# A change to a kernel

A Trainium2 kernel in Tile. Each change is traced through the code before it is run; then its result is given, and at the end why.

## The inputs

From the reference program:

~~~python
kernel_name = 'mk_macaron_d1_jaxref_r4_2dcbd9'
~~~

The reference program's inputs, by name, type and shape:

~~~text
L0_attn_x: float32 [8, 512, 512]
L0_attn_Wq: float32 [512, 1024]
L0_attn_Wk: float32 [512, 256]
L0_attn_Wv: float32 [512, 128]
L0_attn_Wo: float32 [512, 512]
L0_attn_lq1: float32 [16, 32]
L0_attn_lq2: float32 [16, 32]
L0_attn_lk1: float32 [16, 32]
L0_attn_lk2: float32 [16, 32]
L0_attn_rms_w: float32 [32]
L0_ffn_router_w: float32 [512, 16]
L0_ffn_router_b: float32 [16]
L0_ffn_expert_w: float32 [512, 512]
L0_ffn_expert_b: float32 [512]
~~~

## The kernel

This version passes the check below. Parts that the changes do not touch are left out, as marked.

~~~python
from contextlib import ExitStack
import concourse.bass as bass
import concourse.tile as tile
from concourse import mybir
from concourse._compat import with_exitstack
from concourse.masks import make_identity
F32 = mybir.dt.float32
I32 = mybir.dt.int32
AF = mybir.ActivationFunctionType
ALU = mybir.AluOpType
AX = mybir.AxisListType
PSUM = bass.MemoryType.PSUM
P = 128
B, S, E = 8, 512, 512
NT = B * S // P
TPB = S // P
EC = E // P
H, KVH, D = 16, 4, 32
R = H // KVH
NEXP = 16
TOPK = B * S // NEXP
LAM_INIT = 0.8 - 0.6 * 1.0
LN_EPS = 1e-5
RMS_EPS = 1e-8
BIG = 1e30
C_COSQ, C_SINQ, C_COSK, C_SINK = 0, S, 2 * S, 3 * S
C_SWAP = 4 * S
C_BLK = C_SWAP + P
C_LOW = C_BLK + P
C_SEG = C_LOW + P
C_ALL = C_SEG + B
@with_exitstack
def macaron_kernel(
    ctx: ExitStack,
    tc: tile.TileContext,
    x: bass.AP,
    wq: bass.AP,
    wk: bass.AP,
    wv: bass.AP,
    wo: bass.AP,
    lq1: bass.AP,
    lq2: bass.AP,
    lk1: bass.AP,
    lk2: bass.AP,
    rms_w: bass.AP,
    router_w: bass.AP,
    router_b: bass.AP,
    expert_w: bass.AP,
    expert_b: bass.AP,
    consts: bass.AP,
    out: bass.AP,
):
    nc = tc.nc
    xt = x.rearrange("b (i p) e -> b p i e", p=P)
    outt = out.rearrange("b (i p) e -> b p i e", p=P)
    keep = ctx.enter_context(tc.tile_pool(name="keep", bufs=1))
# ... lines 57 to 105 stand in the diff
    neglam = keep.tile([P, H], F32, name="neglam")
    with tc.tile_pool(name="prep", bufs=1) as prep:
        sums = []
        for n, (a, c) in enumerate(((lq1, lk1), (lq2, lk2))):
            ta = prep.tile([P, H, D], F32, name=f"lqt{n}", tag=f"lqt{n}")
            tb = prep.tile([P, H, D], F32, name=f"lkt{n}", tag=f"lkt{n}")
            nc.gpsimd.dma_start(ta, a.partition_broadcast(P))
            nc.gpsimd.dma_start(tb, c.partition_broadcast(P))
            nc.vector.tensor_mul(ta, ta, tb)
            s = prep.tile([P, H], F32, name=f"lsum{n}", tag=f"lsum{n}")
            nc.vector.tensor_reduce(s, ta, AX.X, ALU.add)
            nc.scalar.activation(s, s, AF.Exp)
            sums.append(s)
# ... lines 119 to 125 stand in the diff
            st = pool.tile([P, 6], F32, name=f"st_{tag}_{i}", tag="st")
            nc.vector.bn_stats(st, x_sb[b][:, i, :])
            nc.vector.bn_aggr(mv[:, i, :], st)
        rstd = pool.tile([P, TPB], F32, name=f"rstd_{tag}", tag="rstd")
        nc.scalar.activation(rstd, mv[:, :, 1], AF.Sqrt, bias=ln_eps)
        nc.vector.reciprocal(rstd, rstd)
        return mv, rstd
    def ffn(f: int, last: bool):
        with tc.tile_pool(name=f"ffn_y{f}", bufs=1) as yp, tc.tile_pool(
            name=f"ffn_w{f}", bufs=2
# ... lines 136 to 141 stand in the diff
                mv, rstd = layernorm_stats(wp, b, f"f{f}_{b}")
                for i in range(TPB):
                    n = b * TPB + i
                    xn = wp.tile([P, E], F32, name=f"xn{f}_{n}", tag="xn")
                    nc.vector.tensor_scalar(
                        xn, x_sb[b][:, i, :], mv[:, i, 0:1], rstd[:, i : i + 1],
                        ALU.subtract, ALU.mult,
                    )
                    tp = pt.tile([P, EC, P], F32, name=f"tp{f}_{n}", tag="tp")
                    for c in range(EC):
                        nc.tensor.transpose(tp[:, c, :], xn[:, c * P : (c + 1) * P], ident)
                    xnT = wp.tile([P, EC, P], F32, name=f"xnT{f}_{n}", tag="xnT")
                    nc.scalar.copy(xnT, tp)
                    yps = py.tile([P, E], F32, name=f"yps{f}_{n}", tag="yps")
                    for c in range(EC):
                        nc.tensor.matmul(
                            lg[:, n, :], xnT[:, c, :], rw_sb[:, c, :],
                            start=(c == 0), stop=(c == EC - 1),
                        )
                    for c in range(EC):
                        nc.tensor.matmul(
                            yps, xnT[:, c, :], we_sb[:, c, :],
                            start=(c == 0), stop=(c == EC - 1),
                        )
                    nc.vector.tensor_add(y_sb[b][:, i, :], yps, eb_sb)
            l_sb = yp.tile([P, NT, NEXP], F32, name=f"l{f}", tag="l")
            nc.vector.tensor_tensor(
                l_sb, lg, rb_sb.unsqueeze(1).to_broadcast([P, NT, NEXP]), ALU.add
            )
            mx = yp.tile([P, NT], F32, name=f"mx{f}", tag="mx")
            nc.vector.tensor_reduce(mx, l_sb, AX.X, ALU.max)
            nc.vector.tensor_tensor(
                l_sb, l_sb, mx.unsqueeze(2).to_broadcast([P, NT, NEXP]), ALU.subtract
            )
            nc.scalar.activation(l_sb, l_sb, AF.Exp)
            sm = yp.tile([P, NT], F32, name=f"sm{f}", tag="sm")
            nc.vector.tensor_reduce(sm, l_sb, AX.X, ALU.add)
            nc.vector.reciprocal(sm, sm)
            pr = yp.tile([P, TPB, B, NEXP], F32, name=f"pr{f}", tag="pr")
            nc.vector.tensor_tensor(
                pr.rearrange("p i b n -> p b i n"),
                l_sb.rearrange("p (b i) n -> p b i n", i=TPB),
                sm.rearrange("p (b i) -> p b i", i=TPB).unsqueeze(3).to_broadcast(
                    [P, B, TPB, NEXP]
                ),
                ALU.mult,
            )
            tp = pt.tile([P, TPB, P], F32, name=f"tps{f}", tag="tp")
            for i in range(TPB):
                nc.tensor.transpose(
                    tp[:, i, :], pr[:, i].rearrange("p b n -> p (b n)"), ident
                )
            st = yp.tile([P, S], F32, name=f"sT{f}", tag="sT")
            nc.vector.tensor_copy(st, tp.rearrange("p i t -> p (i t)"))
            thr = yp.tile([P, 1], I32, name=f"thr{f}", tag="thr")
            nc.vector.memset(thr, 0)
            gt = yp.tile([P, S], F32, name=f"gt{f}", tag="gt")
            for bit in range(29, -1, -1):
                cand = wp.tile([P, 1], I32, name=f"cand{f}_{bit}", tag="cand")
                nc.vector.tensor_scalar(cand, thr, 1 << bit, None, ALU.bitwise_or)
                cnt = wp.tile([P, 1], F32, name=f"cnt{f}_{bit}", tag="cnt")
                nc.vector.tensor_scalar(
                    gt, st, cand.bitcast(F32), None, ALU.is_ge, ALU.add, accum_out=cnt
                )
                tot = p1.tile([P, 1], F32, name=f"tot{f}_{bit}", tag="tot")
                nc.tensor.matmul(tot, blk, cnt, start=True, stop=True)
                ge = wp.tile([P, 1], I32, name=f"ge{f}_{bit}", tag="ge")
                nc.vector.tensor_scalar(ge, tot, TOPK - 0.5, None, ALU.is_ge)
                nc.vector.scalar_tensor_tensor(
                    thr, ge, bit, thr, ALU.logical_shift_left, ALU.bitwise_or
                )
            tf = thr.bitcast(F32)
            cg = yp.tile([P, 1], F32, name=f"cg{f}", tag="cg")
            ce = yp.tile([P, 1], F32, name=f"ce{f}", tag="ce")
            eq = yp.tile([P, S], F32, name=f"eq{f}", tag="eq")
            nc.vector.tensor_scalar(gt, st, tf, None, ALU.is_gt, ALU.add, accum_out=cg)
            nc.vector.tensor_scalar(eq, st, tf, None, ALU.is_equal, ALU.add, accum_out=ce)
            tot = p1.tile([P, 1], F32, name=f"tote{f}", tag="tot")
            nc.tensor.matmul(tot, blk, cg, start=True, stop=False)
            nc.tensor.matmul(tot, low, ce, start=False, stop=True)
            need = yp.tile([P, 1], F32, name=f"need{f}", tag="need")
            nc.vector.tensor_scalar(need, tot, -1.0, float(TOPK), ALU.mult, ALU.add)
            rank = yp.tile([P, S], F32, name=f"rank{f}", tag="rank")
            nc.vector.tensor_tensor_scan(rank, eq, eq, 0.0, ALU.add, ALU.max)
            nc.vector.scalar_tensor_tensor(eq, rank, need, eq, ALU.is_le, ALU.mult)
            nc.vector.tensor_add(gt, gt, eq)
            nc.vector.tensor_mul(gt, gt, st)
            cps = p1.tile([P, TPB, B], F32, name=f"cps{f}", tag="tot")
            for i in range(TPB):
                nc.tensor.matmul(
                    cps[:, i, :], gt[:, i * P : (i + 1) * P], seg, start=True, stop=True
                )
            wt = yp.tile([P, TPB, B], F32, name=f"wt{f}", tag="wt")
            nc.vector.tensor_scalar(wt, cps, 0.5, None, ALU.mult)
            for b in range(B):
                for i in range(TPB):
                    nc.vector.scalar_tensor_tensor(
                        x_sb[b][:, i, :], y_sb[b][:, i, :], wt[:, i, b : b + 1],
                        x_sb[b][:, i, :], ALU.mult, ALU.add,
                    )
                if last:
# ... lines 243 to 453 stand in the diff
_OUT = ((B, S, E), "float32")
def _constants():
    import numpy as np
    c = np.zeros((P, C_ALL), np.float32)
    p = np.arange(P)
    theta = (1.0 / np.float32(10000.0) ** (np.arange(0, 2 * D, 2, dtype=np.float32) / np.float32(2 * D))).astype(np.float32)
    ang = np.arange(S, dtype=np.float32)[None, :] * theta[(p % (2 * D)) // 2][:, None]
    cos, sin = np.cos(ang), np.sin(ang)
    sin = np.where(p % 2 == 0, -1.0, 1.0)[:, None].astype(np.float32) * sin
    neg = np.float32(-1.0 / np.sqrt(D))
    c[:, C_COSQ : C_COSQ + S], c[:, C_SINQ : C_SINQ + S] = neg * cos, neg * sin
    c[:, C_COSK : C_COSK + S], c[:, C_SINK : C_SINK + S] = cos, sin
    c[p, C_SWAP + (p ^ 1)] = 1.0
    same = p[:, None] % NEXP == p[None, :] % NEXP
    c[:, C_BLK : C_BLK + P] = same
    c[:, C_LOW : C_LOW + P] = same & (p[:, None] // NEXP < p[None, :] // NEXP)
    c[p, C_SEG + p // NEXP] = 1.0
    return c
def kernel(**inputs):
    import numpy as np
    import concourse.bacc as bacc
    from concourse.bass_utils import run_bass_kernel_spmd
    a = {n: np.asarray(v) for n, v in inputs.items()}
    wq = a["L0_attn_Wq"].reshape(E, 2, 2, R, 2 * D).transpose(0, 1, 3, 2, 4).reshape(E, 2 * H * D)
    wo = a["L0_attn_Wo"].reshape(KVH, R, D, E).transpose(1, 0, 2, 3).reshape(E, E)
    arrays = {
        "x": a["L0_attn_x"],
        "wq": wq,
        "wk": a["L0_attn_Wk"],
        "wv": a["L0_attn_Wv"],
        "wo": wo,
        "lq1": a["L0_attn_lq1"],
        "lq2": a["L0_attn_lq2"],
        "lk1": a["L0_attn_lk1"],
        "lk2": a["L0_attn_lk2"],
        "rms_w": a["L0_attn_rms_w"],
        "router_w": a["L0_ffn_router_w"],
        "router_b": a["L0_ffn_router_b"],
        "expert_w": a["L0_ffn_expert_w"],
        "expert_b": a["L0_ffn_expert_b"],
        "consts": _constants(),
    }
    arrays = {f"in_{n}_dram": np.ascontiguousarray(v) for n, v in arrays.items()}
    nc = bacc.Bacc("TRN2", target_bir_lowering=False, num_devices=1)
    args = [
        nc.dram_tensor(n, v.shape, mybir.dt.from_np(v.dtype), kind="ExternalInput").ap()
        for n, v in arrays.items()
    ]
    args.append(
# ... lines 503 to 508 left out
~~~

## The check

Each version is built for the chip and then run in the instruction-level simulator with its race detector on. The run must end, and the outputs must be finite and agree with the reference within bounds. A version can fail by a data race, a semaphore race, a deadlock, NaN or inf, wrong values, a read of memory that it has not written, or a refusal by the build. The simulator fills memory that was never written with NaN and refuses most reads of bytes that still belong to an earlier tile. Tile gives a tile its slot at its first write; tiles of one tag take their slots in the order in which the code first writes them, while other ready work may be reordered; a deadlock over slots is found when the kernel is built.

## Change 1, to the kernel above

~~~diff
--- before.py
+++ after.py
@@ -57,49 +57,46 @@
     x_sb = [keep.tile([P, TPB, E], F32, name=f"x{b}", tag=f"x{b}") for b in range(B)]
     for b in range(B):
         (nc.sync if b % 2 == 0 else nc.scalar).dma_start(x_sb[b], xt[b])
-    we_sb = keep.tile([P, EC, E], F32, name="we_sb")
     rw_sb = keep.tile([P, EC, NEXP], F32, name="rw_sb")
-    eb_sb = keep.tile([P, E], F32, name="eb_sb")
     rb_sb = keep.tile([P, NEXP], F32, name="rb_sb")
     nc.gpsimd.dma_start(rw_sb, router_w.rearrange("(c p) n -> p c n", p=P))
-    nc.gpsimd.dma_start(we_sb, expert_w.rearrange("(c p) n -> p c n", p=P))
-    nc.gpsimd.dma_start(eb_sb, expert_b.partition_broadcast(P))
     nc.gpsimd.dma_start(rb_sb, router_b.partition_broadcast(P))
-    cst = keep.tile([P, C_ALL], F32, name="cst")
-    nc.gpsimd.dma_start(cst, consts)
-    cosq, sinq = cst[:, C_COSQ : C_COSQ + S], cst[:, C_SINQ : C_SINQ + S]
-    cosk, sink = cst[:, C_COSK : C_COSK + S], cst[:, C_SINK : C_SINK + S]
-    swap = cst[:, C_SWAP : C_SWAP + P]
-    blk = cst[:, C_BLK : C_BLK + P]
-    low = cst[:, C_LOW : C_LOW + P]
-    seg = cst[:, C_SEG : C_SEG + B]
+    cst = keep.tile([P, C_BLK - C_COSK], F32, name="cst")
+    nc.gpsimd.dma_start(cst, consts[:, C_COSK:C_BLK])
+    cosk, sink = cst[:, :S], cst[:, S : 2 * S]
+    swap = cst[:, C_SWAP - C_COSK : C_SWAP - C_COSK + P]
     ident = keep.tile([P, P], F32, name="ident")
     make_identity(nc, ident)
     mpos = keep.tile([P, S], F32, name="mpos")
-    mneg = keep.tile([P, S], F32, name="mneg")
-    for m, fill in ((mpos, BIG), (mneg, -BIG)):
-        nc.gpsimd.memset(m, 0.0)
+    nc.gpsimd.memset(mpos, 0.0)
+    nc.gpsimd.affine_select(
+        out=mpos, in_=mpos, compare_op=ALU.is_ge, fill=BIG, base=S - P, pattern=[[-1, S]],
+        channel_multiplier=1,
+    )
+    hsum = keep.tile([P, 4], F32, name="hsum")
+    nc.gpsimd.memset(hsum, 1.0 / D)
+    for base, mult in ((0, 1), (D - 1, -1)):
         nc.gpsimd.affine_select(
-            out=m,
-            in_=m,
-            compare_op=ALU.is_ge,
-            fill=fill,
-            base=S - P,
-            pattern=[[-1, S]],
-            channel_multiplier=1,
+            out=hsum, in_=hsum, compare_op=ALU.is_ge, fill=0.0, base=base,
+            pattern=[[-D * mult, 4]], channel_multiplier=mult,
         )
+    mhalf = keep.tile([P, 2 * H], F32, name="mhalf")
+    nc.gpsimd.memset(mhalf, -0.5)
     ln_eps = keep.tile([P, 1], F32, name="ln_eps")
     nc.gpsimd.memset(ln_eps, LN_EPS)
-    rms_eps = keep.tile([P, 1], F32, name="rms_eps")
-    nc.gpsimd.memset(rms_eps, RMS_EPS)
     wq_sb = keep.tile([P, EC, 2 * H * D], F32, name="wq_sb")
     wk_sb = keep.tile([P, EC, 2 * KVH * D], F32, name="wk_sb")
     wv_sb = keep.tile([P, EC, KVH * D], F32, name="wv_sb")
-    wo_sb = keep.tile([P, R, E], F32, name="wo_sb")
+    wo_sb = keep.tile([P, 2, 2, E], F32, name="wo_sb")
     nc.gpsimd.dma_start(wk_sb, wk.rearrange("(c p) n -> p c n", p=P))
     nc.gpsimd.dma_start(wv_sb, wv.rearrange("(c p) n -> p c n", p=P))
     nc.gpsimd.dma_start(wq_sb, wq.rearrange("(c p) n -> p c n", p=P))
-    nc.gpsimd.dma_start(wo_sb, wo.rearrange("(r p) n -> p r n", p=P))
+    wo_v = wo.rearrange("(rh rl gp par d) n -> par rh d gp rl n", rh=2, rl=2, gp=2, par=2)
+    for par in range(2):
+        for rh in range(2):
+            p0 = (2 * par + rh) * D
+            for gp in range(2):
+                nc.sync.dma_start(wo_sb[p0 : p0 + D, gp], wo_v[par, rh, :, gp])
     rms_sb = keep.tile([P, 1], F32, name="rms_sb")
     for g in range(KVH):
         nc.gpsimd.dma_start(rms_sb[g * D : (g + 1) * D, :], rms_w.rearrange("(d o) -> d o", o=1))
@@ -119,7 +116,8 @@
         nc.vector.tensor_sub(neglam, sums[1], sums[0])
         nc.vector.tensor_scalar_add(neglam, neglam, -LAM_INIT)
         nc.vector.tensor_scalar(rms_sb, rms_sb, 1.0 - LAM_INIT, None, ALU.mult)
-        nc.vector.tensor_scalar(wo_sb, wo_sb, rms_sb, None, ALU.mult)
+        wo_f = wo_sb.rearrange("p a b n -> p (a b n)")
+        nc.vector.tensor_scalar(wo_f, wo_f, rms_sb, None, ALU.mult)
     def layernorm_stats(pool, b, tag):
         mv = pool.tile([P, TPB, 2], F32, name=f"mv_{tag}", tag="mv")
         for i in range(TPB):
@@ -136,6 +134,14 @@
         ) as wp, tc.tile_pool(name=f"ffn_t{f}", bufs=2, space=PSUM) as pt, tc.tile_pool(
             name=f"ffn_p{f}", bufs=3, space=PSUM
         ) as py, tc.tile_pool(name=f"ffn_1{f}", bufs=1, space=PSUM) as p1:
+            we_sb = yp.tile([P, EC, E], F32, name=f"we{f}", tag="we")
+            eb_sb = yp.tile([P, E], F32, name=f"eb{f}", tag="eb")
+            nc.sync.dma_start(we_sb, expert_w.rearrange("(c p) n -> p c n", p=P))
+            nc.sync.dma_start(eb_sb, expert_b.partition_broadcast(P))
+            sel = yp.tile([P, C_ALL - C_BLK], F32, name=f"sel{f}", tag="sel")
+            nc.sync.dma_start(sel, consts[:, C_BLK:])
+            blk, low = sel[:, :P], sel[:, P : 2 * P]
+            seg = sel[:, C_SEG - C_BLK : C_SEG - C_BLK + B]
             y_sb = [yp.tile([P, TPB, E], F32, name=f"y{f}_{b}", tag=f"y{b}") for b in range(B)]
             lg = p1.tile([P, NT, NEXP], F32, name=f"lg{f}", tag="lg")
             for b in range(B):
@@ -243,211 +249,452 @@
                     (nc.sync if b % 2 == 0 else nc.scalar).dma_start(outt[b], x_sb[b])
     def attention():
         with tc.tile_pool(name="at", bufs=2) as ap, tc.tile_pool(
-            name="at_sc", bufs=2, space=PSUM
-        ) as psc, tc.tile_pool(name="at_t", bufs=3, space=PSUM) as pt, tc.tile_pool(
-            name="at_av", bufs=1, space=PSUM
-        ) as pav:
-            def bank(name):
-                return pt.tile([P, 4, P], F32, name=name, tag="t")
-            def load_tokens(b):
-                mv, rstd = layernorm_stats(ap, b, f"a{b}")
-                hT = ap.tile([P, EC, S], F32, name=f"hT{b}", tag="hT", bufs=1)
+            name="at_sc", bufs=1, space=PSUM
+        ) as psc, tc.tile_pool(name="at_t", bufs=1, space=PSUM) as pt, tc.tile_pool(
+            name="at_m", bufs=2, space=PSUM
+        ) as pm, tc.manual_schedule():
+            QSCALE = -1.0 / float(D) ** 0.5
+            def misc(name):
+                return pm.tile([P, S], F32, name=name, tag="m")
+            def norm_chain(b, st):
+                st["mv"] = ap.tile([P, TPB, 2], F32, name=f"mv{b}", tag="mv")
+                rstd = ap.tile([P, TPB], F32, name=f"rstd{b}", tag="rstd")
+                nmr = ap.tile([P, TPB], F32, name=f"nmr{b}", tag="nmr")
+                st["hT"] = ap.tile([P, EC, S], F32, name=f"hT{b}", tag="hT", bufs=1)
+                mv = st["mv"]
+                def stats(i):
+                    s6 = ap.tile([P, 6], F32, name=f"s6_{b}_{i}", tag="s6")
+                    nc.vector.bn_stats(s6, x_sb[b][:, i, :])
+                    nc.vector.bn_aggr(mv[:, i, :], s6)
+                def scale():
+                    nc.gpsimd.tensor_scalar(rstd, mv[:, :, 1], LN_EPS, None, ALU.add)
+                    nc.gpsimd.tensor_tensor(rstd, rstd, mhalf[:, :TPB], ALU.pow)
+                    nc.gpsimd.tensor_tensor(nmr, mv[:, :, 0], rstd, ALU.mult)
+                    nc.gpsimd.tensor_scalar(nmr, nmr, -1.0, None, ALU.mult)
+                hs = {}
+                def apply(i):
+                    hs[i] = ap.tile([P, E], F32, name=f"h{b}_{i}", tag="h", bufs=1)
+                    nc.gpsimd.tensor_scalar(
+                        hs[i], x_sb[b][:, i, :], rstd[:, i : i + 1], nmr[:, i : i + 1],
+                        ALU.mult, ALU.add,
+                    )
+                ps = {}
+                def turn_pe(i):
+                    ps[i] = misc(f"htp{b}_{i}")
+                    for c in range(EC):
+                        nc.tensor.transpose(
+                            ps[i][:, c * P : (c + 1) * P], hs[i][:, c * P : (c + 1) * P], ident
+                        )
+                def turn_act(i):
+                    nc.scalar.copy(
+                        st["hT"][:, :, i * P : (i + 1) * P],
+                        ps[i].rearrange("p (c t) -> p c t", c=EC),
+                    )
                 for i in range(TPB):
-                    h = ap.tile([P, E], F32, name=f"h{b}_{i}", tag="h")
-                    nc.vector.tensor_scalar(
-                        h, x_sb[b][:, i, :], mv[:, i, 0:1], rstd[:, i : i + 1],
-                        ALU.subtract, ALU.mult,
-                    )
-                    tp = bank(f"htp{b}_{i}")
-                    for c in range(EC):
-                        nc.tensor.transpose(tp[:, c, :], h[:, c * P : (c + 1) * P], ident)
-                    nc.scalar.copy(hT[:, :, i * P : (i + 1) * P], tp)
-                vps = bank(f"vps{b}")
+                    yield dict(DVE=lambda i=i: stats(i), cost=0.8)
+                yield dict(POOL=lambda: (scale(), apply(0)), cost=1.0)
                 for i in range(TPB):
+                    yield dict(
+                        PE=lambda i=i: turn_pe(i), ACT=lambda i=i: turn_act(i),
+                        POOL=(lambda i=i: apply(i + 1)) if i + 1 < TPB else None, cost=1.0,
+                    )
+            def value_chain(b, st):
+                v = ap.tile([P, TPB, KVH * D], F32, name=f"v{b}", tag="v")
+                st["v"] = v
+                ps = {}
+                def pe(h):
+                    ps[h] = misc(f"vps{b}_{h}")
+                    for ii in range(2):
+                        i = 2 * h + ii
+                        for c in range(EC):
+                            nc.tensor.matmul(
+                                ps[h][:, ii * P : (ii + 1) * P],
+                                st["hT"][:, c, i * P : (i + 1) * P], wv_sb[:, c, :],
+                                start=(c == 0), stop=(c == EC - 1),
+                            )
+                def act(h):
+                    nc.scalar.copy(
+                        v[:, 2 * h : 2 * h + 2, :].rearrange("p i d -> p (i d)"),
+                        ps[h][:, : 2 * P],
+                    )
+                for h in range(2):
+                    yield dict(PE=lambda h=h: pe(h), ACT=lambda h=h: act(h), cost=2.0)
+            def rope_chain(b, gp, n, st):
+                name = f"r{b}_{gp}_{n}"
+                c0 = gp * P if n == 0 else (gp * R + n - 1) * P
+                w = wk_sb if n == 0 else wq_sb
+                t = {}
+                def a_pe():
+                    t["ps"] = misc(f"{name}_ps")
                     for c in range(EC):
                         nc.tensor.matmul(
-                            vps[:, i, :], hT[:, c, i * P : (i + 1) * P], wv_sb[:, c, :],
+                            t["ps"], w[:, c, c0 : c0 + P], st["hT"][:, c, :],
                             start=(c == 0), stop=(c == EC - 1),
                         )
-                v = ap.tile([P, TPB, KVH * D], F32, name=f"v{b}", tag="v")
-                nc.scalar.copy(v, vps)
-                return hT, v
-            def rope(hT, w, cos, sin, name, tag, bufs):
-                ps = bank(f"{name}_ps").rearrange("p a t -> p (a t)")
-                for c in range(EC):
-                    nc.tensor.matmul(
-                        ps, w[:, c, :], hT[:, c, :], start=(c == 0), stop=(c == EC - 1)
-                    )
-                raw = ap.tile([P, S], F32, name=f"{name}_raw", tag="raw")
-                nc.scalar.copy(raw, ps)
-                sw = bank(f"{name}_sw").rearrange("p a t -> p (a t)")
-                nc.tensor.matmul(sw, swap, raw, start=True, stop=True)
-                o = ap.tile([P, S], F32, name=name, tag=tag, bufs=bufs)
-                nc.vector.tensor_mul(o, sw, sin)
-                nc.gpsimd.tensor_mul(raw, raw, cos)
-                nc.vector.tensor_add(o, o, raw)
-                return o
-            def project(b, gp, hT):
-                k = rope(hT, wk_sb[:, :, gp * P : (gp + 1) * P], cosk, sink, f"k{b}_{gp}", "k", 3)
-                q = []
-                for r in range(R):
-                    n = gp * R + r
-                    q.append(
-                        rope(hT, wq_sb[:, :, n * P : (n + 1) * P], cosq, sinq,
-                             f"q{b}_{gp}_{r}", "q", 9)
-                    )
-                return k, q
+                def a_act():
+                    t["raw"] = ap.tile([P, S], F32, name=f"{name}_raw", tag="raw")
+                    nc.scalar.activation(
+                        t["raw"], t["ps"], AF.Copy, scale=1.0 if n == 0 else QSCALE
+                    )
+                def b_pe():
+                    t["sw"] = misc(f"{name}_sw")
+                    nc.tensor.matmul(t["sw"], swap, t["raw"], start=True, stop=True)
+                def b_pool():
+                    t["rc"] = ap.tile([P, S], F32, name=f"{name}_rc", tag="rc")
+                    nc.gpsimd.tensor_mul(t["rc"], t["raw"], cosk)
+                def b_dve():
+                    o = ap.tile([P, S], F32, name=name, tag=f"kq{n}")
+                    st["kq"][gp][n] = o
+                    nc.vector.tensor_mul(o, t["sw"], sink)
+                def c_dve():
+                    o = st["kq"][gp][n]
+                    nc.vector.tensor_add(o, o, t["rc"])
+                yield dict(PE=a_pe, ACT=a_act, cost=3.5)
+                yield dict(PE=b_pe, POOL=b_pool, DVE=b_dve, cost=1.2)
+                yield dict(DVE=c_dve, cost=0.6)
+            def finish_chain(b, i, st):
+                name = f"f{b}_{i}"
+                aT = st["aT"][:, i]
+                t = {}
+                def a_pool():
+                    t["sq"] = ap.tile([P, 4, P], F32, name=f"{name}_sq", tag="sq", bufs=1)
+                    nc.gpsimd.tensor_mul(t["sq"], aT, aT)
+                    t["u"] = ap.tile([P, H], F32, name=f"{name}_u", tag="u")
+                    z2 = st["z2"][:, i * H : (i + 1) * H]
+                    nc.gpsimd.tensor_tensor(t["u"], z2, z2, ALU.mult)
+                def b_pe():
+                    t["ss"] = misc(f"{name}_ss")
+                    for c in range(4):
+                        nc.tensor.matmul(
+                            t["ss"][:, c * 4 : (c + 1) * 4], t["sq"][:, c, :], hsum,
+                            start=True, stop=True,
+                        )
+                def b_dve():
+                    nc.vector.scalar_tensor_tensor(
+                        t["u"], t["u"], RMS_EPS, t["ss"][:, :H], ALU.mult, ALU.add
+                    )
+                def b_pool():
+                    nc.gpsimd.tensor_tensor(t["u"], t["u"], mhalf[:, :H], ALU.pow)
+                    t["ux"] = ap.tile([P, 4, P], F32, name=f"{name}_ux", tag="sq", bufs=1)
+                    nc.gpsimd.tensor_copy(
+                        t["ux"].rearrange("p c (h d) -> p (c h) d", d=D),
+                        t["u"].unsqueeze(2).to_broadcast([P, H, D]),
+                    )
+                def c_pe():
+                    t["f"] = misc(f"{name}_f")
+                    for c in range(4):
+                        nc.tensor.transpose(
+                            t["f"][:, c * P : (c + 1) * P],
+                            t["ux"][:, c, :], ident,
+                        )
+                def c_dve():
+                    t["an"] = ap.tile([P, 4, P], F32, name=f"{name}_an", tag="sq", bufs=1)
+                    nc.vector.tensor_tensor(
+                        t["an"], aT, t["f"].rearrange("p (c q) -> p c q", c=4), ALU.mult
+                    )
+                def d_pe():
+                    t["o"] = misc(f"{name}_o")
+                    for c in range(4):
+                        nc.tensor.matmul(
+                            t["o"], t["an"][:, c, :], wo_sb[:, c // 2, c % 2, :],
+                            start=(c == 0), stop=(c == 3),
+                        )
+                def d_dve():
+                    nc.vector.tensor_add(x_sb[b][:, i, :], x_sb[b][:, i, :], t["o"])
+                yield dict(POOL=a_pool, cost=0.5)
+                yield dict(PE=b_pe, DVE=b_dve, POOL=b_pool, cost=1.0)
+                yield dict(PE=c_pe, DVE=c_dve, cost=1.0)
+                yield dict(PE=d_pe, DVE=d_dve, cost=3.5)
             def scores(u):
-                b, gp, i, par, r, k, q = (u[x] for x in ("b", "gp", "i", "par", "r", "k", "q"))
-                name = f"{b}_{gp}_{i}_{par}_{r}"
-                n = (i + 1) * P
-                sc = psc.tile([P, 2, S], F32, name=f"sc{name}", tag="sc")
-                e = ap.tile([P, 2, S], F32, name=f"e{name}", tag="e", bufs=3)
-                nb = ap.tile([P, 2], F32, name=f"nb{name}", tag="nb", bufs=4)
-                z = ap.tile([P, 2], F32, name=f"z{name}", tag="z", bufs=4)
-                for a in range(2):
-                    d0 = (2 * par + a) * D
-                    nc.tensor.matmul(
-                        sc[:, a, :n], q[r][d0 : d0 + D, i * P : (i + 1) * P],
-                        k[d0 : d0 + D, :n], start=True, stop=True,
-                    )
-                for a in range(2):
-                    nc.vector.tensor_tensor_reduce(
-                        out=e[:, a, :n], in0=sc[:, a, :n], in1=mpos[:, S - n :],
-                        scale=1.0, scalar=3e38, op0=ALU.add, op1=ALU.min,
-                        accum_out=nb[:, a : a + 1],
-                    )
-                    nc.scalar.activation(
-                        e[:, a, :n], e[:, a, :n], AF.Exp, bias=nb[:, a : a + 1], scale=-1.0,
-                        accum_out=z[:, a : a + 1],
-                    )
-                u.update(name=name, n=n, e=e, z=z)
+                i, n, nr, r0 = u["i"], u["n"], u["nr"], u["r0"]
+                kq = u["st"]["kq"][u["gp"]]
+                u["sc"] = [
+                    psc.tile([P, S], F32, name=f"sc{u['id']}_{j}", tag=f"sc{j}")
+                    for j in range(4)
+                ]
+                for r in range(nr):
+                    for j in range(4):
+                        nc.tensor.matmul(
+                            u["sc"][j][:, r * n : (r + 1) * n],
+                            kq[1 + r0 + r][j * D : (j + 1) * D, i * P : (i + 1) * P],
+                            kq[0][j * D : (j + 1) * D, :n], start=True, stop=True,
+                        )
+            def energies(u, js):
+                n, nr = u["n"], u["nr"]
+                if js[0] == 0:
+                    u["e"] = ap.tile([P, 4, S], F32, name=f"e{u['id']}", tag="e")
+                    u["nb"] = ap.tile([P, 4 * R], F32, name=f"nb{u['id']}", tag="nb")
+                    u["z"] = ap.tile([P, 4 * R], F32, name=f"z{u['id']}", tag="z")
+                for j in js:
+                    for r in range(nr):
+                        c = j * nr + r
+                        nc.vector.tensor_tensor_reduce(
+                            out=u["e"][:, j, r * n : (r + 1) * n],
+                            in0=u["sc"][j][:, r * n : (r + 1) * n], in1=mpos[:, S - n :],
+                            scale=1.0, scalar=3e38, op0=ALU.add, op1=ALU.min,
+                            accum_out=u["nb"][:, c : c + 1],
+                        )
+            def exps(u):
+                n, nr = u["n"], u["nr"]
+                for j in range(4):
+                    for r in range(nr):
+                        c = j * nr + r
+                        e = u["e"][:, j, r * n : (r + 1) * n]
+                        nc.scalar.activation(
+                            e, e, AF.Exp, bias=u["nb"][:, c : c + 1], scale=-1.0,
+                            accum_out=u["z"][:, c : c + 1],
+                        )
+            def factors(u):
+                nr = u["nr"]
+                u["rz"] = ap.tile([P, 4 * R], F32, name=f"rz{u['id']}", tag="rz")
+                nc.vector.reciprocal(u["rz"][:, : 4 * nr], u["z"][:, : 4 * nr])
+                u["nrz"] = ap.tile([P, 2, R], F32, name=f"nrz{u['id']}", tag="nrz")
+                rz0 = u["rz"][:, : 4 * nr].rearrange("p (q a r) -> p q a r", q=2, a=2)[:, :, 0, :]
+                nc.vector.tensor_scalar(u["nrz"][:, :, :nr], rz0, -1.0, None, ALU.mult)
+            def weigh(u):
+                n, nr, r0, gp = u["n"], u["nr"], u["r0"], u["gp"]
+                zl = ap.tile([P, 2, R], F32, name=f"zl{u['id']}", tag="zl")
+                z0 = u["z"][:, : 4 * nr].rearrange("p (q a r) -> p q a r", q=2, a=2)[:, :, 0, :]
+                nl = neglam.rearrange("p (g q r) -> p g q r", g=2, q=2)[:, gp, :, r0 : r0 + nr]
+                nc.gpsimd.tensor_tensor(zl[:, :, :nr], z0, nl, ALU.mult)
+                for par in range(2):
+                    j = 2 * par + 1
+                    for r in range(nr):
+                        c = j * nr + r
+                        e = u["e"][:, j, r * n : (r + 1) * n]
+                        nc.gpsimd.tensor_scalar(
+                            e, e, u["rz"][:, c : c + 1], zl[:, par, r : r + 1], ALU.mult, ALU.mult
+                        )
+                    ed = u["e"][:, j, : nr * n].rearrange("p (r n) -> p r n", r=nr)[:, :, n - P :]
+                    nc.gpsimd.affine_select(
+                        out=ed, in_=ed, compare_op=ALU.is_ge, fill=-BIG, base=0,
+                        pattern=[[0, nr], [-1, P]], channel_multiplier=1,
+                    )
             def difference(u):
-                name, n, e, z = (u[x] for x in ("name", "n", "e", "z"))
-                g = 2 * u["gp"] + u["par"]
-                h = g * R + u["r"]
-                rz = ap.tile([P, 2], F32, name=f"rz{name}", tag="rz", bufs=4)
-                nc.vector.reciprocal(rz, z)
-                cf = ap.tile([P, 1], F32, name=f"cf{name}", tag="cf", bufs=4)
-                nc.vector.scalar_tensor_tensor(
-                    cf, z[:, 0:1], neglam[:, h : h + 1], rz[:, 1:2], ALU.mult, ALU.mult
+                n, nr = u["n"], u["nr"]
+                u["t"] = ap.tile([P, 2, S], F32, name=f"t{u['id']}", tag="t")
+                u["nm"] = ap.tile([P, 2, R], F32, name=f"nm{u['id']}", tag="nm")
+                for par in range(2):
+                    for r in range(nr):
+                        s = slice(r * n, (r + 1) * n)
+                        nc.vector.tensor_tensor_reduce(
+                            out=u["t"][:, par, s], in0=u["e"][:, 2 * par, s],
+                            in1=u["e"][:, 2 * par + 1, s],
+                            scale=u["nrz"][:, par, r : r + 1], scalar=3e38,
+                            op0=ALU.add, op1=ALU.min, accum_out=u["nm"][:, par, r : r + 1],
+                        )
+            def exps2(u):
+                n, nr, gp, i = u["n"], u["nr"], u["gp"], u["i"]
+                z2 = u["st"]["z2"]
+                for par in range(2):
+                    for r in range(nr):
+                        rr = u["r0"] + r
+                        col = i * H + (gp * 2 + rr % 2) * 4 + par * 2 + rr // 2
+                        t = u["t"][:, par, r * n : (r + 1) * n]
+                        nc.scalar.activation(
+                            t, t, AF.Exp, bias=u["nm"][:, par, r : r + 1], scale=-1.0,
+                            accum_out=z2[:, col : col + 1],
+                        )
+            def turn_pe(u):
+                n, nr, i = u["n"], u["nr"], u["i"]
+                if u["r0"] == 0:
+                    u["grp"]["eT"] = ap.tile(
+                        [P, 2, i + 1, R, P], F32, name=f"eT{u['id']}", tag=f"eT{i % 2}", bufs=1
+                    )
+                u["tp"] = [
+                    pt.tile([P, S], F32, name=f"tp{u['id']}_{par}", tag=f"tp{par}")
+                    for par in range(2)
+                ]
+                for par in range(2):
+                    for c in range(i + 1):
+                        for r in range(nr):
+                            o = (c * nr + r) * P
+                            nc.tensor.transpose(
+                                u["tp"][par][:, o : o + P],
+                                u["t"][:, par, r * n + c * P : r * n + (c + 1) * P], ident,
+                            )
+            def turn_copy(u, par):
+                nr, r0, i = u["nr"], u["r0"], u["i"]
+                o = u["grp"]["eT"][:, par, :, r0 : r0 + nr, :]
+                s = u["tp"][par][:, : (i + 1) * nr * P].rearrange(
+                    "p (c r t) -> p c r t", c=i + 1, r=nr
                 )
-                t = ap.tile([P, S], F32, name=f"t{name}", tag="t", bufs=3)
-                nc.vector.scalar_tensor_tensor(
-                    t[:, :n], e[:, 1, :n], cf, e[:, 0, :n], ALU.mult, ALU.add
+                if par == 0:
+                    nc.vector.tensor_copy(o, s)
+                else:
+                    nc.scalar.copy(o, s)
+            def values_pe(u):
+                i, gp = u["i"], u["gp"]
+                eT, v = u["grp"]["eT"], u["st"]["v"]
+                av = misc(f"av{u['id']}")
+                u["av"] = av
+                for c in range(i + 1):
+                    for par in range(2):
+                        g = 2 * gp + par
+                        for rh in range(2):
+                            p0 = (2 * par + rh) * D
+                            nc.tensor.matmul(
+                                av[p0 : p0 + D, : 2 * P], v[:, c, g * D : (g + 1) * D],
+                                eT[:, par, c, 2 * rh : 2 * rh + 2, :].rearrange(
+                                    "p r t -> p (r t)"
+                                ),
+                                start=(c == 0), stop=(c == i), tile_position=(0, p0),
+                            )
+            def values_out(u):
+                gp, i = u["gp"], u["i"]
+                nc.vector.tensor_copy(
+                    u["st"]["aT"][:, i, 2 * gp : 2 * gp + 2, :].rearrange("p r t -> p (r t)"),
+                    u["av"][:, : 2 * P],
                 )
-                m = ap.tile([P, 1], F32, name=f"m{name}", tag="m", bufs=4)
-                nc.vector.tensor_tensor_reduce(
-                    out=t[:, :n], in0=t[:, :n], in1=mneg[:, S - n :], scale=1.0, scalar=-3e38,
-                    op0=ALU.add, op1=ALU.max, accum_out=m,
-                )
-                nm = ap.tile([P, 1], F32, name=f"nm{name}", tag="nm", bufs=4)
-                nc.vector.scalar_tensor_tensor(nm, m, -1.0, rz[:, 0:1], ALU.mult, ALU.mult)
-                col = u["i"] * H + u["r"] * KVH + g
-                nc.scalar.activation(
-                    t[:, :n], t[:, :n], AF.Exp, bias=nm, scale=rz[:, 0:1],
-                    accum_out=u["z2"][:, col : col + 1],
-                )
-                u.update(e2=t)
-            def turn(u):
-                name, i, r, e2 = (u[x] for x in ("name", "i", "r", "e2"))
-                g = 2 * u["gp"] + u["par"]
-                tp = bank(f"tp{name}")
-                for c in range(i + 1):
-                    nc.tensor.transpose(tp[:, c, :], e2[:, c * P : (c + 1) * P], ident)
-                if r == 0:
-                    eT = ap.tile([P, TPB, R, P], F32, name=f"eT{name}", tag="eT")
-                    u["group"]["eT"] = eT
-                eT = u["group"]["eT"]
-                nc.scalar.copy(eT[:, : i + 1, r, :], tp[:, : i + 1, :])
-                if r < R - 1:
-                    return
-                pair = u["pair"]
-                if u["par"] == 0:
-                    pair["av"] = pav.tile([P, S], F32, name=f"av{name}", tag="av")
-                av = pair["av"]
-                for c in range(i + 1):
-                    nc.tensor.matmul(
-                        av[g * D : (g + 1) * D, :], u["v"][:, c, g * D : (g + 1) * D],
-                        eT[:, c].rearrange("p r t -> p (r t)"),
-                        start=(c == 0), stop=(c == i),
-                    )
-                if u["par"] == 1:
-                    p0 = 2 * u["gp"] * D
-                    nc.vector.tensor_copy(
-                        u["aT"][p0 : p0 + 2 * D, i, :], av[p0 : p0 + 2 * D, :]
-                    )
-            def finish(b, aT, z2):
-                a_sb = aT.rearrange("p i (h d) -> p i h d", d=D)
-                ss = ap.tile([P, TPB * H], F32, name=f"ss{b}", tag="ss", bufs=1)
-                for i in range(TPB):
-                    tp = bank(f"atp{b}_{i}")
-                    for r in range(R):
-                        nc.tensor.transpose(tp[:, r, :], aT[:, i, r * P : (r + 1) * P], ident)
-                    nc.scalar.copy(a_sb[:, i].rearrange("p h d -> p (h d)"),
-                                   tp.rearrange("p r t -> p (r t)"))
-                    sq = ap.tile([P, H, D], F32, name=f"sq{b}_{i}", tag="h")
-                    nc.gpsimd.tensor_mul(sq, a_sb[:, i], a_sb[:, i])
-                    nc.vector.tensor_reduce(ss[:, i * H : (i + 1) * H], sq, AX.X, ALU.add)
-                rz2 = ap.tile([P, TPB * H], F32, name=f"rz2_{b}", tag="rz2", bufs=1)
-                nc.vector.reciprocal(rz2, z2)
-                nc.vector.tensor_mul(ss, ss, rz2)
-                nc.vector.tensor_mul(ss, ss, rz2)
-                nc.scalar.activation(ss, ss, AF.Sqrt, bias=rms_eps, scale=1.0 / D)
-                nc.vector.reciprocal(ss, ss)
-                nc.vector.tensor_mul(ss, ss, rz2)
-                for i in range(TPB):
-                    nc.vector.tensor_tensor(
-                        a_sb[:, i], a_sb[:, i],
-                        ss[:, i * H : (i + 1) * H].unsqueeze(2).to_broadcast([P, H, D]),
-                        ALU.mult,
-                    )
-                    af = a_sb[:, i].rearrange("p h d -> p (h d)")
-                    tp = bank(f"otp{b}_{i}")
-                    for r in range(R):
-                        nc.tensor.transpose(tp[:, r, :], af[:, r * P : (r + 1) * P], ident)
-                    anT = ap.tile([P, R, P], F32, name=f"anT{b}_{i}", tag="raw")
-                    nc.scalar.copy(anT, tp)
-                    ops = bank(f"ops{b}_{i}").rearrange("p a t -> p (a t)")
-                    for r in range(R):
-                        nc.tensor.matmul(
-                            ops, anT[:, r, :], wo_sb[:, r, :], start=(r == 0), stop=(r == R - 1)
-                        )
-                    nc.vector.tensor_add(x_sb[b][:, i, :], x_sb[b][:, i, :], ops)
-            late, later = [], []
-            def step(u):
+            def run(item, skip=()):
+                for eng in ("PE", "ACT", "DVE", "POOL"):
+                    if eng not in skip and item.get(eng):
+                        item[eng]()
+            def new_batch(b):
+                return dict(kq=[{}, {}])
+            sts = {0: new_batch(0)}
+            for ch in (norm_chain(0, sts[0]), value_chain(0, sts[0]),
+                       *(rope_chain(0, 0, n, sts[0]) for n in range(R + 1))):
+                for it in ch:
+                    run(it)
+            blocks = []
+            phases = []
+            for b in range(B):
+                for gp in range(2):
+                    first = len(blocks)
+                    for i in range(TPB):
+                        nr = (4, 2, 1, 1)[i]
+                        grp = {}
+                        for r0 in range(0, R, nr):
+                            blocks.append(dict(
+                                id=f"{b}_{gp}_{i}_{r0}", b=b, gp=gp, i=i, n=(i + 1) * P, nr=nr,
+                                r0=r0, grp=grp, last=(r0 + nr == R), phase=2 * b + gp,
+                                k=len(blocks),
+                            ))
+                    phases.append((first, len(blocks)))
+            done = {}
+            def chains(ph):
+                b, gp = divmod(ph, 2)
+                if gp == 0:
+                    for n in range(R + 1):
+                        yield None, rope_chain(b, 1, n, sts[b])
+                        if b > 0 and n in (1, 3):
+                            yield (b - 1, 1, 2 + n // 2), finish_chain(b - 1, 2 + n // 2, sts[b - 1])
+                else:
+                    if b + 1 < B:
+                        sts[b + 1] = new_batch(b + 1)
+                        yield None, norm_chain(b + 1, sts[b + 1])
+                    yield (b, 1, 0), finish_chain(b, 0, sts[b])
+                    if b + 1 < B:
+                        yield "wait", value_chain(b + 1, sts[b + 1])
+                        for n in range(R + 1):
+                            yield None, rope_chain(b + 1, 0, n, sts[b + 1])
+                            if n == 1:
+                                yield (b, 1, 1), finish_chain(b, 1, sts[b])
+                    else:
+                        yield "wait", finish_chain(b, 1, sts[b])
+            class Side:
+                def __init__(self, ph):
+                    self.todo = [(need, list(ch)) for need, ch in chains(ph)]
+                    self.total = sum(it["cost"] for _, ch in self.todo for it in ch)
+                    self.spent = 0.0
+                    self.turn = 0
+                def next(self, not_from=None):
+                    ok = []
+                    for need, ch in self.todo:
+                        if need == "wait" and ok:
+                            break
+                        if need is None or need == "wait" or need in done:
+                            ok.append(ch)
+                        if len(ok) == 2 or need == "wait":
+                            break
+                    if not ok:
+                        return None
+                    self.turn += 1
+                    ch = ok[self.turn % len(ok)]
+                    if ch is not_from:
+                        return None
+                    it = ch.pop(0)
+                    self.todo = [x for x in self.todo if x[1]]
+                    self.spent += it["cost"]
+                    return it, ch
+            def take(side, until, most=99):
+                items, ch = [], None
+                while side.todo and len(items) < most and side.spent < until * side.total - 1e-6:
+                    got = side.next(ch if most < 99 else None)
+                    if got is None:
+                        break
+                    it, ch = got
+                    items.append(it)
+                return items
+            K = len(blocks)
+            side = None
+            for k in range(K + 4):
+                u = blocks[k] if k < K else None
+                get = lambda d: blocks[k - d] if 0 <= k - d < K else None
+                u1, u2, u3 = get(1), get(2), get(3)
+                if u is not None and (k == 0 or blocks[k - 1]["phase"] != u["phase"]):
+                    if u["gp"] == 0:
+                        st = sts[u["b"]]
+                        st["aT"] = ap.tile([P, TPB, 4, P], F32, name=f"aT{u['b']}", tag="aT",
+                                           bufs=1)
+                        st["z2"] = ap.tile([P, TPB * H], F32, name=f"z2_{u['b']}", tag="z2")
+                    side = Side(u["phase"])
+                    lo, hi = phases[u["phase"]]
+                    tot = sum(blocks[m]["nr"] * blocks[m]["n"] + 400 * blocks[m]["nr"]
+                              for m in range(lo, hi - 1))
+                    acc = 0.0
                 if u is not None:
+                    u["st"] = sts[u["b"]]
+                if k == 0:
                     scores(u)
-                if later:
-                    turn(later.pop(0))
-                if late:
-                    w = late.pop(0)
-                    difference(w)
-                    later.append(w)
                 if u is not None:
-                    late.append(u)
-            hT, v = load_tokens(0)
-            first = project(0, 0, hT)
-            for b in range(B):
-                aT = ap.tile([P, TPB, S], F32, name=f"aT{b}", tag="aT", bufs=1)
-                z2 = ap.tile([P, TPB * H], F32, name=f"z2_{b}", tag="z2")
-                for gp in range(2):
-                    if gp == 1:
-                        first = project(b, 1, hT)
-                    k, q = first
-                    for i in range(TPB):
-                        pair = {}
-                        for par in range(2):
-                            group = {}
-                            for r in range(R):
-                                step(dict(b=b, gp=gp, i=i, par=par, r=r, k=k, q=q, v=v, aT=aT,
-                                          z2=z2, pair=pair, group=group))
-                step(None)
-                step(None)
-                if b + 1 < B:
-                    hT, v = load_tokens(b + 1)
-                    first = project(b + 1, 0, hT)
-                finish(b, aT, z2)
+                    w = u["nr"] * u["n"] + 400 * u["nr"]
+                    half, full = (acc + w / 2) / tot, (acc + w) / tot
+                    acc += w
+                else:
+                    half = full = 2.0
+                if u3 is not None and u3["last"]:
+                    values_pe(u3)
+                change = k + 1 < K and blocks[k + 1]["phase"] != u["phase"]
+                f1 = [] if change else take(side, half, 1 if u3 is not None and u3["last"] else 2)
+                for it in f1:
+                    if it.get("PE"):
+                        it["PE"]()
+                if u2 is not None:
+                    exps2(u2)
+                if u is not None:
+                    energies(u, (0, 1))
+                if u1 is not None:
+                    factors(u1)
+                    weigh(u1)
+                if u is not None:
+                    energies(u, (2, 3))
+                if u2 is not None:
+                    turn_pe(u2)
+                if k + 1 < K:
+                    blocks[k + 1]["st"] = sts[blocks[k + 1]["b"]]
+                    if change:
+                        for it in take(side, 2.0):
+                            run(it)
+                    scores(blocks[k + 1])
+                if u is not None:
+                    exps(u)
+                if u3 is not None and u3["last"]:
+                    values_out(u3)
+                    done[(u3["b"], u3["gp"], u3["i"])] = k
+                if u2 is not None:
+                    turn_copy(u2, 0)
+                    turn_copy(u2, 1)
+                for it in f1:
+                    run(it, skip=("PE",))
+                for it in take(side, full):
+                    run(it)
+                if u1 is not None:
+                    difference(u1)
+            for i in (2, 3):
+                for it in finish_chain(B - 1, i, sts[B - 1]):
+                    run(it)
     ffn(0, False)
     attention()
     ffn(1, True)
~~~

### Trace

1. Hunks in order.
   - Setup: `we_sb`, `eb_sb` and the selector matrices leave `keep`. `cst` shrinks to 1152 columns, `mneg` and `rms_eps` go, `hsum` and `mhalf` come, and `wo_sb` becomes [P,2,2,E] filled by eight DMAs.
   - Prep: `wo_f` is a flat view for the rms scaling.
   - FFN: `we_sb`, `eb_sb` and `sel` are loaded inside `yp`.
   - Attention: fully rewritten. PSUM tags are sc0..sc3, tp0, tp1 and m. SBUF tags are hT, h, v, kq0..4, raw, rc, sq, e, t, eT0, eT1, aT, z2 and small ones. The order is written by hand under `tc.manual_schedule()`.

2. Setup operands. `consts[:, C_COSK:C_BLK]` spans 2S+P = 1152 columns, so `cosk`, `sink` and `swap` at 0, 512 and 1024 match the load. `hsum` keeps 1/D where p − 32c ≥ 0 and 31 − p + 32c ≥ 0, which is head c's 32 rows. The eight `wo_sb` loads cover p0 = 0, 64, 32, 96 with gp 0 and 1, hence all 128 partitions and both halves. `sel` holds 264 columns, and `seg` starts at 256. Each is written before it is read.

3. PSUM in attention: four sc tags at one buffer, two tp tags at one, and m at two give 4+2+2 = 8 banks. Score matmuls for different j use different row groups but each has its own bank `sc{j}`, as the Trainium skill requires of row tiles. The four value matmuls share a bank in four different quadrants, where one quadrant's `start` clears no other's bits.

4. SBUF total, per partition. In `keep`: x 65536, wq 16384, wo 8192, cst 4608, wk 4096, wv 2048, mpos 2048, ident 512, and about 600 of small tiles: about 104,000. In `at`: hT 8192, h 2048, v 4096, raw and rc 8192, kq 20480, sq 2048, e 16384, t 8192, eT0 12288, eT1 16384, aT 8192 = 106,496, plus about 1,500 small. The sum is near 212,000 against about 208 KiB (about 212,800). It fits narrowly, so the build is not shown to run out of space here.

5. Pipeline lifetimes. A phase has blocks 0; 1,2; 3–6; 7–10 for i = 0..3, so the `last` ones are 0, 2, 6 and 10. At trip k the code does `values_pe(u3)`, `exps2(u2)`, energies of k, scores of k+1, and `difference(u1)`.
   - e(k) is last read at k+1, so two buffers suffice.
   - t(k−1) is written at the end of k and last read at k+1.
   - eT0 for i=2 is first written at phase trip 5, after i=0's values at trip 3. eT1 for i=3 is written at trip 9, after i=1's values at trip 5. Both hold with one buffer.

6. kq and hT. The next phase's kq{n} is the second of two slots; the phase before it had its last scores issued one trip before the change. hT (one buffer) for b+1 is written in phase gp=1, and all `rope_chain(b, 1, n, …)` were emptied by `take(side, 2.0)` at the change. In `f1`, the last norm item may pair with value h=0, whose PE part reads token tiles 0 and 1, already copied. These orders hold.

7. Tag m, two slots: `av` is open from `values_pe` to `values_out`, and `f1` is then limited to one item. With no `av`, two items use two slots. At a phase change u3 is block 7, not last, so no `av` is open. Enough by itself, if `values_out` can run.

8. aT: can one buffer carry two batches? It is `name=f"aT{u['b']}", tag="aT", bufs=1`. aT{b} takes its slot at its first write, `values_out` of (b, gp=0, i=0). That is block 0 of the phase, as u3 at phase trip 3. The last accesses of aT{b−1} are in `finish_chain(b - 1, 2 + n // 2, sts[b - 1])`, queued by `chains` for phase gp=0 of batch b: i=2 after rope 1, i=3 after rope 3.

9. Running b=1, phase 2. Block 10 of phase 1 reaches `values_out` at phase trip 2, which writes aT0's i=3 and sets `done[(0, 1, 3)]`. Thus finish(0,3) cannot begin before the end of trip 2. Side total: five ropes at 5.3 and two finishes at 6.0 = 38.5. Block weights are 2112, 1312, 1312, 784×4, then 912×3, tot = 10608. After trip 2 the target is 4736/10608 = 0.446, or about 17 units. `next` offers the first two eligible chains: rope 0 and rope 1 use 10.6, and then finish(0,2) alternates with rope 2, both ending at about 22. So finish(0,3) has not finished, and has hardly started, when trip 3 calls `values_out`.

10. Consequence. At trip 3, `nc.vector.tensor_copy(u["st"]["aT"][:, i, …])` needs the only aT slot. aT0 is released only after all its accessors, among them `c_dve` of finish(0,3): `nc.vector.tensor_tensor(t["an"], aT, …)`. That is a later VectorE instruction in the written order. In that order the copy waits on an instruction behind it on its own queue.

11. Could reordering rescue it, should `manual_schedule` permit any? The av tile of block 0 holds one m bank until the copy runs. At trip 5 `values_pe` of block 2 writes a second av, whose `values_out` needs the same aT1. Now both m banks are held. The side work before trip 5's f1 reaches at most about 0.594×38.5 ≈ 23 units, so finish(0,3) still has misc tiles coming after that av. Tiles of one tag are first written in code order, so its `ss`, `f` and `o` tiles cannot pass the second av. aT0 therefore cannot be released; the cycle stands either way.

12. Step 5's check does not extend to aT, because its readers are side chains and not pipeline trips. z2, read by the same chains, has the default two buffers, so it has room for both batches; aT does not.

13. Remaining places. `weigh` fills -BIG in the diagonal block; with a negative scale it becomes large and positive, and `Exp` at scale −1 gives 0. GpSimd operands in the printed chains are SBUF tiles, never PSUM. The `sq` tag at one buffer passes through sq, ux and an in sequence within a chain.

14. Weighing: the aT slot cycle is fixed by the code order and does not depend on timing. It should be found while the kernel is being built, before any value is computed. The narrow space sum is the only rival for an earlier stop, and it fits on paper. The forecast is a deadlock over the single aT slot at batch 1.

Verdict before the run: it deadlocks (chance of passing: 6 in 100).

### Result

The version deadlocked.

~~~text
DeadlockException: Deadlock detected!
Tile aT1_3029 (needed by I-3388, InstTensorCopy from kernel.py::545) is waiting for a slot of tag 'aT' of pool 'at' (bufs=1); all of that tag's slots are held by aT0_1416.
Tile r1_1_3_ps_3393 (needed by I-3394, InstMatmult from kernel.py::330) is waiting for a slot of tag 'm' of pool 'at_m' (bufs=2); all of that tag's slots are held by av1_0_0_0_3328, f0_2_f_3333.
If the tiles on a line above must be live at the same time, raise bufs= for their tag or give some of them another tag.
  line 752, in kernel: with tile.TileContext(nc) as tc:
~~~

## Trying a fix

Steps 8 to 10 hold the deciding fault: aT1_3029, needed by the tensor copy I-3388, waits for the one aT slot held by aT0_1416. The second line follows: av1_0_0_0_3328 and f0_2_f_3333 fill tag m, so r1_1_3_ps_3393 waits. A second printed ordering slip, "wait" before `finish_chain(b, 1, sts[b])`, is mended too.

~~~diff
--- before.py
+++ after.py
@@ -355,5 +355,5 @@
             def finish_chain(b, i, st):
                 name = f"f{b}_{i}"
-                aT = st["aT"][:, i]
+                aT = st["aT"][i]
                 t = {}
                 def a_pool():
@@ -544,5 +544,5 @@
                 gp, i = u["gp"], u["i"]
                 nc.vector.tensor_copy(
-                    u["st"]["aT"][:, i, 2 * gp : 2 * gp + 2, :].rearrange("p r t -> p (r t)"),
+                    u["st"]["aT"][i][:, 2 * gp : 2 * gp + 2, :].rearrange("p r t -> p (r t)"),
                     u["av"][:, : 2 * P],
                 )
@@ -593,5 +593,5 @@
                                 yield (b, 1, 1), finish_chain(b, 1, sts[b])
                     else:
-                        yield "wait", finish_chain(b, 1, sts[b])
+                        yield (b, 1, 1), finish_chain(b, 1, sts[b])
             class Side:
                 def __init__(self, ph):
@@ -637,6 +637,8 @@
                     if u["gp"] == 0:
                         st = sts[u["b"]]
-                        st["aT"] = ap.tile([P, TPB, 4, P], F32, name=f"aT{u['b']}", tag="aT",
-                                           bufs=1)
+                        st["aT"] = [
+                            ap.tile([P, 4, P], F32, name=f"aT{u['b']}_{i}", tag=f"aT{i}", bufs=1)
+                            for i in range(TPB)
+                        ]
                         st["z2"] = ap.tile([P, TPB * H], F32, name=f"z2_{u['b']}", tag="z2")
                     side = Side(u["phase"])
~~~

Four aT tiles of 2048 bytes keep the 8192 total. Rows 0 and 1 are finished in the phase before their reuse; finish(0,2) ends at trip 4, before trip 9 writes its tile; finish(0,3) ends before the phase does. In the last phase finish(7,1) now needs done (7,1,1), set at trip 5, where "wait" let it start at trip 0 on a half-written row. Code beyond batch 1 was never scheduled, so a hidden fault or wrong values remain the risk. Chance of passing: 77 in 100.

The patched version passed the check.

The deadlock is gone and the patched version passes, though it was not run on a chip. Four tiles of 2048 bytes let each row be reused once its own readers are done, so the patch cures the fault and adds no wait to the aT rows. It gives up only the early start of finish(7,1), which read a half-written row. No run tested that hunk alone.

## Why change 1 failed

A slot is freed only when every access to its tile has run. With `bufs=1`, no access to one batch's tile may therefore wait, directly or through other work, for the next batch's first write or for an instruction held behind it in its queue. Here the VectorE copy that first writes aT1 is emitted at phase trip 3, and `c_dve` of finish(0,2) and of finish(0,3), which read aT0 on VectorE, are emitted after it. The earlier kernel also had `bufs=1` for aT, but it emitted `finish(b, aT, z2)` whole before the next batch wrote aT.

On a chip. The build stops while the instructions are being ordered, so no program exists and nothing reaches a chip.

On a chip. The build stops while the instructions are being ordered, so no program exists and nothing reaches a chip.

The trace in hindsight. Steps 8 and 10 decided it, with the end of step 9, that finish(0,3) is not done when trip 3 writes aT1.

Step 9 is false in "finish(0,2) alternates with rope 2, both ending at about 22". Run by hand, rope 2 ends at 17.4 units, finish(0,2) reaches its transpose item at 18.4, and rope 3 comes next; the last item of finish(0,2) ends at 25.4.

Step 11 is false in "reaches at most about 0.594×38.5 ≈ 23 units": `take` may overshoot its target, and by hand 25.4 units are spent after trip 4, with finish(0,3) still not begun. Its "Now both m banks are held" is reasoned for a reordering of VectorE work; in the failing build the banks are full at trip 3, with one av tile and one tile of finish(0,2).

No step looks at the last phase, where "wait" let finish(7,1) start without its `done` key. The message could not show this, because the build stopped at batch 1.

The space sum of step 4 holds: the patched version keeps the same aT total and passes.

To carry over. When work that reads a batch's tile is spread as side items into the next batch's loop, find the trip at which the next batch first writes that tag. With `bufs=1`, check that no reader of the earlier tile, and nothing that such a reader waits for, is held behind that write. Emitting every earlier reader, and everything that such a reader waits for, before the write is a safe way to get this, but a reader on another queue may come later if nothing that it needs waits for the write. Check also that each side item that reads a tile is held back until the tile's writes have been emitted, in the last phase too.
